# A change to a kernel

A Trainium2 kernel in Tile. Each change is traced through the code before it is run; then its result is given, and at the end why.

## The inputs

From the reference program:

~~~python
kernel_name = 'mk_xattn_seq_d4_seqx_r4_974c2d'
~~~

The reference program's inputs, by name, type and shape:

~~~text
x: float32 [4, 1024, 256]
ctx_1024: float32 [4, 77, 256]
mask_1x1xSxS_bk0: bool [1, 1, 1024, 1024]
L0_xattn_sa_wq: float32 [256, 256]
L0_xattn_sa_bq: float32 [256]
L0_xattn_sa_wk: float32 [256, 256]
L0_xattn_sa_bk: float32 [256]
L0_xattn_sa_wv: float32 [256, 256]
L0_xattn_sa_bv: float32 [256]
L0_xattn_sa_wo: float32 [256, 256]
L0_xattn_sa_bo: float32 [256]
L0_xattn_ca_wq: float32 [256, 256]
L0_xattn_ca_bq: float32 [256]
L0_xattn_ca_wk: float32 [256, 256]
L0_xattn_ca_bk: float32 [256]
L0_xattn_ca_wv: float32 [256, 256]
L0_xattn_ca_bv: float32 [256]
L0_xattn_ca_wo: float32 [256, 256]
L0_xattn_ca_bo: float32 [256]
L0_xattn_ff_w1: float32 [256, 1024]
L0_xattn_ff_b1: float32 [1024]
L0_xattn_ff_w2: float32 [1024, 256]
L0_xattn_ff_b2: float32 [256]
L0_xattn_ln1_g: float32 [256]
L0_xattn_ln1_b: float32 [256]
L0_xattn_ln2_g: float32 [256]
L0_xattn_ln2_b: float32 [256]
L0_xattn_ln3_g: float32 [256]
L0_xattn_ln3_b: float32 [256]
L1_xattn_Wq: float32 [3, 256, 256]
L1_xattn_bq: float32 [3, 256]
L1_xattn_Wk: float32 [3, 256, 256]
L1_xattn_bk: float32 [3, 256]
L1_xattn_Wv: float32 [3, 256, 256]
L1_xattn_bv: float32 [3, 256]
L1_xattn_gamma: float32 [3, 256]
L1_xattn_beta: float32 [3, 256]
L1_xattn_Wff: float32 [3, 256, 256]
L1_xattn_bff: float32 [3, 256]
L2_xattn_Wq: float32 [256, 256]
L2_xattn_bq: float32 [256]
L2_xattn_Wk: float32 [256, 256]
L2_xattn_bk: float32 [256]
L2_xattn_Wv: float32 [256, 256]
L2_xattn_bv: float32 [256]
L2_xattn_Wo: float32 [256, 256]
L2_xattn_bo: float32 [256]
L2_xattn_gamma: float32 [256]
L2_xattn_beta: float32 [256]
L3_xattn_Wq: float32 [256, 256]
L3_xattn_bq: float32 [256]
L3_xattn_Wk: float32 [256, 256]
L3_xattn_bk: float32 [256]
L3_xattn_Wv: float32 [256, 256]
L3_xattn_bv: float32 [256]
L3_xattn_ln_gamma: float32 [256]
L3_xattn_ln_beta: float32 [256]
~~~

## The kernel

This version passes the check below. Parts that the changes do not touch are left out, as marked.

~~~python
from contextlib import ExitStack
import concourse.bass as bass
import concourse.tile as tile
from concourse import mybir
from concourse._compat import with_exitstack
from concourse.bass import ts
from concourse.masks import make_identity
F32 = mybir.dt.float32
BF16 = mybir.dt.bfloat16
U8 = mybir.dt.uint8
AF = mybir.ActivationFunctionType
ALU = mybir.AluOpType
AX = mybir.AxisListType
PSUM = bass.MemoryType.PSUM
P = 128
NB, S, C, SC = 4, 1024, 256, 77
NT = S // P
NC = C // P
G = 4
# ... lines 20 to 24 left out
FEW = 32
class Heads:
    def __init__(self, dh, slot, ka, kb, vw):
        self.dh, self.slot, self.ka, self.kb, self.vw = dh, slot, ka, kb, vw
        self.J = P // slot
        self.n = G * self.J
        self.vs = dh + 1
        self.vcols = self.n * self.vs + vw - self.vs
        self.orows = P if self.J > 1 else vw
H16 = Heads(dh=16, slot=32, ka=16, kb=17, vw=32)
H4 = Heads(dh=64, slot=128, ka=97, kb=97, vw=65)
ATT = ["sa", "ca", "l1_0", "l1_1", "l1_2", "l2", "l3"]
COL_ATT = {n: 8 * i for i, n in enumerate(ATT)}
COL_LN = 8 * len(ATT)
COL_B1 = COL_LN + 12
NCOLS = COL_B1 + 8
# ... lines 41 to 50 left out
        self.cost, self.f, self.test, self.lag = cost, f, test, lag
class Steps(list):
    def add(self, cost, f, *a, test=None, lag=0.0):
        self.append(Step(cost, lambda: f(*a), test, lag))
# ... lines 55 to 62 left out
        step = self.lists[i].pop(0)
# ... lines 64 to 96 left out
        left = pump.lists[0]
        before = None
# ... lines 99 to 125 left out
        self.net, self.l, self.b = net, layer, b
# ... lines 127 to 131 left out
class Cross16(Item):
    units, cost = 2 * G, 2.4
    def start(self):
        net, l, b, h = self.net, self.l, self.b, H16
        nc, work, x = net.nc, net.work, net.x[b]
        steps = l.steps() if b == 0 else Steps()
# ... lines 138 to 149 stand in the diff
        def norm(c):
            if l.norm is None:
                self.xn = x[:, 4 * c : 4 * c + 4, :]
                return
            mv, rstd = self.mv, self.rstd
            self.xn = net.tile("F", [P, 4, C], name="xn")
# ... lines 156 to 160 left out
        def turn(c, cc):
            pt = net.p1.tile([P, 512], F32, tag="p1", name="pt")
            for i in range(4):
                nc.tensor.transpose(pt[:, ts(i, P)], self.xn[:, i, ts(cc, P)], net.ident)
            at = None if l.norm is None else COL_LN + 4 * (l.norm - 1) + cc
            g, be = (None, None) if at is None else (net.cols[:, at : at + 1], net.cols[:, at + 2 : at + 3])
# ... lines 167 to 187 stand in the diff
            step(0, norm, c, lag=3 * ln)
            step(0.5, turn, c, 0)
# ... lines 190 to 205 stand in the diff
        for i in range(4):
            nc.tensor.transpose(pm[: h.n, ts(i, P)], self.mx[:, 4 * c + i, :], net.ident)
        sh = net.tile("sh", [h.n, 512], name="sh")
        nc.scalar.copy(sh, pm[: h.n, :])
        for g in range(G):
            nc.sync.dma_start(out=self.qt[g // 2][h.dh :: h.slot, g % 2, ts(c, 512)], in_=sh[ts(g, h.J), :])
    def attend(self):
        net, l, h = self.net, self.l, H16
        nc, work = net.nc, net.work
        self.att = net.tile("D", [P, NT, C], name="att")
        for n, c in enumerate(self.cs):
            for g in range(G):
                if g == 0:
                    net.pipe.pump.until(lambda: self.halves > n)
                yield lambda: self.scores(g, c)
# ... lines 221 to 233 stand in the diff
        net.pipe.later("col", 0, lambda: self.weighted(g, c, pt))
    def weighted(self, g, c, pt):
        net, l, h = self.net, self.l, H16
# ... lines 237 to 248 stand in the diff
        nc = net.nc
        pt = net.p1.tile([P, 4, P], F32, tag="p1", name="pt")
        for i in range(4):
            nc.tensor.transpose(pt[:, i, :], ot[:, ts(i, P)], net.ident)
        by_head = pt.rearrange("p i (j s) -> p i j s", s=h.slot)
        r = net.small.tile([P, 4, h.J], F32, tag="r", name="r")
        nc.vector.reciprocal(r, by_head[:, :, :, h.dh])
        o = self.place(self.att[:, 4 * c : 4 * c + 4, :], g)
        nc.vector.tensor_tensor(
            o, by_head[:, :, :, 0 : h.dh], r.unsqueeze(3).to_broadcast([P, 4, h.J, h.dh]), ALU.mult
# ... lines 259 to 266 stand in the diff
        steps = Steps()
        step = steps.add
        def turn(c, cc):
            if c == self.cs[0] and cc == 0:
                self.aT = net.tile("C", [P, NC, S], name="aT")
            pt = net.p1.tile([P, 512], F32, tag="p1", name="pt")
# ... lines 273 to 276 left out
            pp = net.p1.tile([P, 2, C], F32, tag="p1", name="pp")
# ... lines 278 to 283 left out
        def plain(c):
            part = slice(4 * c, 4 * c + 4)
# ... lines 286 to 310 left out
class Layer16:
    def __init__(self, net, name, scale, norm=None, eps=None, has_wo=True, out=None, ff=None):
        self.net, self.name, self.has_wo = net, name, has_wo
        self.scale, self.norm, self.eps, self.out, self.ff = scale, norm, eps, out, ff
# ... lines 315 to 327 stand in the diff
            self.bv = net.small.tile([P, NC], F32, tag="bvc", name="bvc", bufs=2)
            nc.sync.dma_start(out=self.bv, in_=rows[0:C].rearrange("(cc p) -> p cc", p=P))
        self.row = net.wpool.tile([P, C], F32, tag="row", name="row", bufs=2)
        nc.gpsimd.dma_start(out=self.row, in_=(rows[C : 2 * C] if has_wo else rows[0:C]).partition_broadcast(P))
# ... lines 332 to 354 stand in the diff
        for i in range(2):
            for cc in range(NC):
                nc.tensor.matmul(
                    pv[:SC, i, :], net.ctxT[:, cc, ts(b + i, SC)], self.w["wv"][:, cc, :], start=cc == 0, stop=cc == NC - 1
                )
        nc.vector.tensor_copy(
            self.heads[:, b : b + 2, :, 0 : h.dh], pv[:SC].rearrange("p k (h d) -> p k h d", d=h.dh)
        )
# ... lines 363 to 370 stand in the diff
class Feed:
    def __init__(self, net):
        self.net = net
    def load(self):
        net, nc, t = self.net, self.net.nc, self.net.t
        self.w1 = net.tile("B", [P, NC, NF * P], name="w1")
        nc.sync.dma_start(out=self.w1, in_=t["ff_w1"].rearrange("(cc p) f -> p cc f", p=P))
        self.w2 = net.tile("B", [P, NF, C], name="w2")
        nc.sync.dma_start(out=self.w2, in_=t["ff_w2"].rearrange("(f p) o -> p f o", p=P))
        self.row = net.wpool.tile([P, C], F32, tag="row", name="row", bufs=2)
        nc.gpsimd.dma_start(out=self.row, in_=t["ff_b2"][0, :].partition_broadcast(P))
    def steps(self, b):
        net, nc, x = self.net, self.net.nc, self.net.x[b]
        s = {}
        steps = Steps()
        step = steps.add
# ... lines 387 to 389 left out
            s["hT"] = net.tile("C", [P, NC, S], name="hF")
# ... lines 391 to 398 left out
            pt = net.p1.tile([P, 512], F32, tag="p1", name="pt")
# ... lines 400 to 408 left out
            pp = net.p1.tile([P, 2, 2 * P], F32, tag="p1", name="pp")
# ... lines 410 to 422 left out
                s["pp"] = net.p1.tile([P, 2, C], F32, tag="p1", name="pp")
# ... lines 424 to 430 left out
        step(0, new, lag=8)
# ... lines 432 to 442 left out
class Layer16Self:
    scale, norm, eps, out, ff, has_wo = 0.25, 1, None, None, None, True
    def __init__(self, net, w):
        self.net, self.w = net, w
        self.bv, self.row = w["bvc"], w["bor"]
        self.nk = len(LAST)
    def block(self, i):
        return self.net.work.tile([P, G, self.nk * P], F32, tag="KA", name="KT", bufs=2)
    def steps(self):
        return []
class Self16(Cross16):
# ... lines 454 to 457 left out
    def start(self):
        net, l, b, h = self.net, self.l, self.b, H16
        nc, work, x = net.nc, net.work, net.x[b]
        n = l.nk * P
        steps = Steps()
        step = steps.add
        def new():
            self.qt = [net.tile("A", [P, 2, S], name="QT") for _ in range(2)]
            self.mx = net.small.tile([P, NT, h.n], F32, tag="mx", name="mx", bufs=2)
# ... lines 467 to 472 left out
            self.hT = net.tile("C", [P, NC, S], name="hT")
# ... lines 474 to 476 left out
            self.xn = net.tile("F", [P, 4, C], name="xn")
# ... lines 478 to 482 left out
        def query(g, c):
            pp = net.p1.tile([P, 512], F32, tag="p1", name="pp")
            for cc in range(NC):
                nc.tensor.matmul(
                    pp, l.w["wq"][:, cc, ts(g, P)], self.hT[:, cc, ts(c, 512)], start=cc == 0, stop=cc == NC - 1
                )
            nc.scalar.activation(
                self.qt[g // 2][:, g % 2, ts(c, 512)], pp, AF.Identity, bias=l.w["cqs"][:, g : g + 1]
            )
        def keys(g):
            pp = net.p1.tile([P, 512], F32, tag="p1", name="pp")
            for cc in range(NC):
                nc.tensor.matmul(pp[:, :n], l.w["wk"][:, cc, ts(g, P)], self.hT[:, cc, S - n : S], start=cc == 0, stop=False)
            row = net.key_row[:, len(LAST) * P - n :]
            nc.tensor.matmul(pp[:, :n], l.w["mark"], row, start=False, stop=True)
            at = COL_ATT["sa"] + 4 + g
            nc.scalar.activation(self.ka[:, g, :], pp[:, :n], AF.Identity, bias=net.cols[:, at : at + 1])
        def values():
            self.v, heads = net.new_v(work, h, P, l.nk, "Vc", 2)
            pv = net.p1.tile([P, l.nk, C], F32, tag="p1", name="pv")
# ... lines 503 to 509 left out
        def maxima(g, t):
            m = 4 // l.nk
            pas = [net.p1.tile([P, m, n], F32, tag="p1", name="pa") for _ in range(h.J)]
            for i in range(m):
                for j in range(h.J):
                    rows = slice(j * h.slot, j * h.slot + h.dh + 2)
                    nc.tensor.matmul(
                        pas[j][:, i, :], self.qt[g // 2][rows, g % 2, ts(t + i, P)], self.ka[rows, g, :],
                        start=True, stop=True,
                    )
            for j in range(h.J):
                nc.vector.tensor_reduce(
                    self.mx[:, t : t + m, g * h.J + j], pas[j], AX.X, ALU.max, negate=True
                )
# ... lines 524 to 530 stand in the diff
                step(0, norm, c, lag=3)
                step(0.5, turn, c, 0)
                step(0.5, turn, c, 1, lag=2)
# ... lines 534 to 540 left out
            for g in range(G):
                if g + 1 < G:
                    step(1.8, query, g + 1, c)
                for t in range(4 * c, 4 * c + 4, 4 // l.nk):
                    step(1.85, maxima, g, t, lag=2.5 if g == G - 1 else 0)
# ... lines 546 to 551 stand in the diff
        for n, c in enumerate(self.cs):
            for g in range(G):
# ... lines 554 to 558 left out
    def scores(self, g, c, k, pts):
        net, l, h = self.net, self.l, H16
        nc = net.nc
        pt = net.tile("B", [P, h.J, 512], name="PT")
        pts.append(pt)
        pbs = [net.pb.tile([P, 2, 512], F32, tag="pb", name="pb") for _ in range(2)]
        for j in range(h.J):
            rows = slice(j * h.slot, j * h.slot + h.dh + 2)
# ... lines 567 to 574 left out
    def weighted(self, g, c, pts):
        net, l, h = self.net, self.l, H16
        nc = net.nc
        po = net.p1.tile([P, 512], F32, tag="p1", name="po")
# ... lines 579 to 584 left out
        ot = net.tile("OT", [P, 512], name="OT")
        nc.vector.tensor_copy(ot, po)
        net.pipe.later("late", 1, lambda: self.normal(g, c, ot))
class LayerFew:
    scale, norm, eps, out, ff, has_wo = 0.25, 1, None, None, None, True
    def __init__(self, net, w):
        self.net, self.w = net, w
        self.bv, self.row = w["bvc"], w["bor"]
    def steps(self):
        steps = Steps()
        net, h = self.net, H16
        def close():
            room, at = net.tile("E", [P, 2 * S], name="room"), 0
            def part(n, dt=F32):
                nonlocal at
                at += n
                return room[:, at - n : at] if dt is F32 else room[:, at - n : at].bitcast(dt)
            for kind in ("wk", "wq"):
                w = self.w[kind + "c"] = part(NC * C).rearrange("p (cc c) -> p cc c", cc=NC)
                net.nc.vector.tensor_copy(
# ... lines 605 to 621 stand in the diff
    cs, units, cost = (1, 0), 4, 2.3
    def start(self):
        net, l, b, h = self.net, self.l, self.b, H16
        nc, x = net.nc, net.x[b]
        steps = l.steps() if b == 0 else Steps()
# ... lines 627 to 633 stand in the diff
            nc.gpsimd.memset(self.v[:, :, h.dh + 1 :], 0.0)
            nc.gpsimd.tensor_copy(self.v[:, :, h.dh], net.own16)
# ... lines 636 to 640 left out
            self.hT = net.tile("C", [P, NC, S], name="hT")
# ... lines 642 to 644 left out
            self.xn = net.tile("F", [P, 4, C], name="xn")
# ... lines 646 to 650 left out
        def query(e, c):
            pp = net.p1.tile([P, 512], F32, tag="p1", name="pp")
            for cc in range(NC):
                nc.tensor.matmul(
                    pp, l.w["wqc"][:, cc, ts(e, P)], self.hT[:, cc, ts(c, 512)], start=cc == 0, stop=cc == NC - 1
                )
            nc.scalar.activation(self.qt[:, e, ts(c, 512)], pp, AF.Identity, bias=net.bias16[:, e : e + 1])
        def keys():
            pp = net.p1.tile([P, 2, FEW], F32, tag="p1", name="pk")
            for e in range(2):
                for cc in range(NC):
                    nc.tensor.matmul(
                        pp[:, e, :], l.w["wkc"][:, cc, ts(e, P)], self.hT[:, cc, S - FEW : S], start=cc == 0, stop=cc == NC - 1
                    )
            for cc in range(NC):
                last = self.hT[:, cc, S - FEW : S]
                nc.gpsimd.tensor_copy(
                    l.last[:, cc, :].rearrange("p (j k) -> p j k", j=4), last.unsqueeze(1).to_broadcast([P, 4, FEW])
                )
            kz, kf = l.kz, l.kf
            sums = net.small.tile([P, 2], F32, tag="ks", name="ks", bufs=1)
            for e in range(2):
                nc.vector.scalar_tensor_tensor(
                    kz[:, e, :], pp[:, e, :], net.bias16[:, 2 + e : 3 + e], net.valid[:, 0, :], ALU.add, ALU.mult
                )
            nc.vector.tensor_reduce(sums, kz, AX.X, ALU.add)
            for e in range(2):
                nc.vector.scalar_tensor_tensor(
                    kf[:, e, :], net.valid[:, 1, :], sums[:, e : e + 1], kz[:, e, :], ALU.mult, ALU.add
                )
                nc.vector.tensor_tensor(
                    self.ka[:, e, :, :], kf[:, e, :].unsqueeze(1).to_broadcast([P, 8, FEW]),
                    net.own8.unsqueeze(2).to_broadcast([P, 8, FEW]), ALU.mult,
                )
        def values():
            pv = net.p1.tile([P, C], F32, tag="p1", name="pv")
            for cc in range(NC):
                nc.tensor.matmul(pv, l.last[:, cc, :], l.w["wv"][:, cc, :], start=cc == 0, stop=cc == NC - 1)
            by_head = pv.rearrange("p (e j s d) -> p e s j d", e=2, s=2, d=h.dh)
            out = self.v.rearrange("p (e s j) r -> p e s j r", e=2, s=2)
# ... lines 691 to 697 stand in the diff
            for e in range(2):
# ... lines 699 to 705 stand in the diff
                step(0, norm, c, lag=3)
                step(0.5, turn, c, 0)
                step(0.5, turn, c, 1, lag=2)
# ... lines 709 to 716 left out
            for t in range(4 * c, 4 * c + 4):
                step(0.9, maxima, t, lag=3 if t % 4 == 3 else 0)
# ... lines 719 to 740 stand in the diff
        for n, c in enumerate(self.cs):
# ... lines 742 to 746 left out
        net = self.net
        nc = net.nc
        pt = net.tile("B", [P, 2, 512], name="PT")
        ps = net.pb.tile([P, 2, 512], F32, tag="pb", name="pb")
# ... lines 751 to 756 left out
        nc.scalar.activation(pt, ps, AF.Exp, bias=net.masked[:, 0:1], scale=self.l.scale)
        for s in range(2):
            net.pipe.later("col", 0, lambda s=s: self.weighted(2 * e + s, c, pt[:, s, :]))
    def weighted(self, g, c, pt):
        net = self.net
        nc = net.nc
        po = net.p1.tile([P, 512], F32, tag="p1", name="po")
        nc.tensor.matmul(po, self.v[:, ts(g, 4), :].rearrange("p j r -> p (j r)"), pt, start=True, stop=True)
        ot = net.tile("OT", [P, 512], name="OT")
# ... lines 766 to 769 left out
        self.net, self.n = net, n
    def load(self):
        net = self.net
        nc, t, work = net.nc, net.t, net.work
        name = f"l1_{self.n}"
        self.w = {}
        for kind in ("wk", "wv", "wq", "wo"):
            w = self.w[kind] = (work if kind == "wk" else net.wpool).tile(
                [P, NC, C], F32, tag="wk4" if kind == "wk" else kind, name=kind, bufs=2 if kind == "wo" else 1
            )
# ... lines 780 to 788 left out
        self.bias = net.small.tile([P, 2, 2], F32, tag="qk_bias", name="qk_bias", bufs=2)
# ... lines 790 to 796 left out
        rows = net.tile("OT", [1, 2 * C], name="rows")
        nc.sync.dma_start(out=rows, in_=t["rows"][ROW[name] : ROW[name] + 1, :])
        self.rows = net.thirds(rows, 2 * C)
        self.gb = work.tile([P, 2 * C], F32, tag="gb", name="gb", bufs=2)
        nc.gpsimd.dma_start(out=self.gb, in_=t["norms"][NORM[name], :].partition_broadcast(P))
    def steps(self):
        steps = Steps()
        steps.add(0, self.load, lag=8)
# ... lines 805 to 812 left out
        net = self.net
        nc, small = net.nc, net.small
# ... lines 815 to 817 left out
        pm = net.p1.tile([P, 512], F32, tag="p1", name="pm")
# ... lines 819 to 822 left out
        self.row = small.tile([1, NB, SC], BF16, tag="crow", name="crow", bufs=1)
# ... lines 824 to 832 left out
    def keys(self, p):
        net, nc = self.net, self.net.nc
        if p == 0:
            self.kt = net.wpool.tile([P, 2, NB * SC], F32, tag="KTc", name="KTc", bufs=1)
            self.v = net.work.tile([SC, NB, C], F32, tag="Vc", name="Vc", bufs=2)
            self.blocks = net.blocks4
        pp = net.p1.tile([P, 512], F32, tag="p1", name="pp")
        out = pp[:, : NB * SC]
        for cc in range(NC):
            nc.tensor.matmul(out, self.w["wk"][:, cc, ts(p, P)], net.ctxT[:, cc, :], start=cc == 0, stop=False)
        row = self.row.rearrange("o b k -> o (b k)")
        nc.tensor.matmul(out, net.ones_rowb[0:1, :], row, start=False, stop=True)
        nc.scalar.activation(self.kt[:, p, :], out, AF.Relu, bias=self.bias[:, 1, p : p + 1])
    def values(self, b):
        net, nc = self.net, self.net.nc
        pv = net.p1.tile([P, 2, C], F32, tag="p1", name="pv")
# ... lines 849 to 860 left out
        net, l, b = self.net, self.l, self.b
        nc, work, x = net.nc, net.work, net.x[b]
        steps = l.steps() if b == 0 else Steps()
        step = steps.add
        def new():
            self.hT = net.tile("C", [P, NC, S], name="hT")
            self.qt = net.tile("A", [P, 2, S], name="QT")
            if l.n:
                self.kt = net.tile("A", [P, 2, S], name="KT")
                self.v = net.tile("D", [P, NT, C], name="V")
# ... lines 871 to 1019 left out
        def step(cost, f, *a, lag=0):
            steps.add(cost, f, *a, test=test, lag=lag)
# ... lines 1022 to 1110 left out
class Net:
# ... lines 1112 to 1114 left out
    def evac(self, out, src, scale=None, bias=None):
        nc = self.nc
        self.flip ^= 1
        if self.flip:
            if scale is None:
                nc.vector.tensor_copy(out, src)
            else:
                nc.vector.tensor_scalar(out, src, scale, bias, ALU.mult, ALU.add)
        elif scale is None:
            nc.scalar.copy(out, src)
        else:
            nc.scalar.activation(out, src, AF.Identity, bias=bias, scale=scale)
# ... lines 1127 to 1168 left out
    def norm_to_channels(self, b, k):
        nc, x = self.nc, self.x[b]
        mv = self.moments(b)
        rstd = self.rsqrt_var(mv, 1e-5)
        hT = self.work.tile([P, NC, S], F32, tag="hT", name="hT", bufs=2)
        for c in range(2):
# ... lines 1175 to 1180 left out
            at = COL_LN + 4 * (k - 1)
            self.to_channels(hT, xn, c, self.cols[:, at : at + 2], self.cols[:, at + 2 : at + 4])
        return hT
    def norm_in_place(self, b, mv, rstd, gb, c):
        nc, x = self.nc, self.x[b]
        for t in range(4 * c, 4 * c + 4):
            tmp = self.work.tile([P, C], F32, tag="tmp", name="tmp", bufs=2)
            nc.vector.scalar_tensor_tensor(
                tmp, x[:, t, :], mv[:, t, 0:1], gb[:, 0:C], ALU.subtract, ALU.mult
            )
            nc.vector.scalar_tensor_tensor(
                x[:, t, :], tmp, rstd[:, t : t + 1], gb[:, C : 2 * C], ALU.mult, ALU.add
            )
    def project_heads(self, outs, src, w, col, func):
        nc = self.nc
        n = src.shape[-1]
        for g in range(G):
# ... lines 1198 to 1211 left out
    def new_v(self, pool, h, rows, kt, tag, bufs):
        nc = self.nc
        v = pool.tile([rows, kt, h.vcols], F32, tag=tag, name=tag, bufs=bufs)
        heads = v[:, :, 0 : h.n * h.vs].rearrange("p k (h d) -> p k h d", d=h.vs)
        nc.gpsimd.memset(heads[:, :, :, h.dh : h.vs], 1.0)
# ... lines 1217 to 1229 stand in the diff
        got["cq"], got["ck"] = COL_ATT[name], COL_ATT[name] + 4
        return got
    def query(self, w, hT, func):
        qt = [self.work.tile([P, S], F32, tag="QT", name="QT", bufs=G) for _ in range(G)]
        self.project_heads(qt, hT, w["wq"], w["cq"], func)
        return qt
    def keys_values(self, h, w, hT, func):
        nc = self.nc
        kt = [self.work.tile([P, S], F32, tag="KT", name="KT", bufs=G) for _ in range(G)]
# ... lines 1239 to 1254 left out
    def shift(self, mp, qt):
        nc = self.nc
        for c in range(2):
            pt = self.p1.tile([P, 512], F32, tag="p1", name="pm")
            for i in range(4):
                nc.tensor.transpose(pt[:, ts(i, P)], mp[:, 4 * c + i, :], self.ident)
            nc.vector.tensor_tensor(qt[:, ts(c, 512)], qt[:, ts(c, 512)], pt, ALU.add)
# ... lines 1262 to 1393 left out
    def few_keys(self, pool):
# ... lines 1395 to 1398 left out
        pm = self.p1.tile([P, 512], F32, tag="p1", name="pm")
# ... lines 1400 to 1409 left out
        nc.vector.tensor_reduce(n, v[:, 0, :], AX.X, ALU.add)
        nc.vector.reciprocal(n, n)
        nc.vector.tensor_scalar(v[:, 1, :], pm[:, 0:FEW], 0.0, n[:, 0:1], ALU.not_equal, ALU.mult)
# ... lines 1413 to 1420 stand in the diff
        nc.vector.tensor_reduce(
# ... lines 1422 to 1431 stand in the diff
        for s in range(2):
            nc.vector.tensor_copy(
# ... lines 1434 to 1443 stand in the diff
            cx = self.small.tile([SC, C], F32, tag="cx", name="cx", bufs=2)
# ... lines 1445 to 1450 left out
    def load_x(self, b):
        self.nc.sync.dma_start(out=self.x[b], in_=self.t["x"][b].rearrange("(t p) c -> p t c", p=P))
    def first_norm(self, pool):
        mv = self.moments(0)
        rstd = self.rsqrt_var(mv, 1e-5)
        hT = self.x[NB - 1].rearrange("p t c -> p (t c)").rearrange("p (cc s) -> p cc s", cc=NC)
        for c in (1, 0):
            xn = pool.tile([P, 4, C], F32, tag="xn", name="xn", bufs=2)
            self.normal(xn, self.x[0], mv, rstd, c)
            for cc in range(NC):
                self.turn_normal(hT, xn, 1, c, cc)
# ... lines 1462 to 1468 stand in the diff
        w["bor"] = self.wpool.tile([P, C], F32, tag="row", name="row", bufs=2)
        nc.gpsimd.dma_start(out=w["bor"], in_=rows[C : 2 * C].partition_broadcast(P))
        if few:
            return w
        one = self.small.tile([1, 16], F32, tag="one16", name="one16", bufs=1)
        nc.gpsimd.memset(one, 1.0)
        at = w["cq"]
        w["cqs"] = self.small.tile([P, G], F32, tag="cqs", name="cqs", bufs=1)
        nc.gpsimd.tensor_copy(w["cqs"], self.cols[:, at : at + G])
        for j in range(h.J):
            p = j * h.slot + h.dh + 1
            nc.gpsimd.dma_start(out=w["cqs"][p : p + 1, :], in_=one[:, 0:G])
        w["mark"] = self.small.tile([1, P], BF16, tag="mark", name="mark", bufs=1)
        nc.gpsimd.memset(w["mark"], 0.0)
        nc.gpsimd.memset(w["mark"][:, h.dh + 1 :: h.slot], 1.0)
        return w
    def branch(self, out):
        nc, tc = self.nc, self.tc
        with tc.tile_pool(name="begin", bufs=1) as pool:
            raw = pool.tile([P, NT, S], U8, tag="rawk", name="rawk")
            for i in range(2):
                part = slice(4 * i, 4 * i + 4)
# ... lines 1491 to 1495 left out
            kind = self.mask_kind(pool, raw)
# ... lines 1497 to 1499 left out
        def asked(i):
            return nc.values_load(
                kind[0:1, i : i + 1], min_val=0, max_val=1,
# ... lines 1503 to 1537 stand in the diff
            masks = []
            for name in ("mask", "maskT"):
                m = pool.tile([P, NT, S], BF16, tag=name, name=name)
# ... lines 1541 to 1545 left out
            def prepare(b):
                hT = self.norm_to_channels(b, 1)
                qt = self.query(w, hT, AF.Identity)
                return (qt, *self.keys_values(H16, w, hT, AF.Identity))
# ... lines 1550 to 1556 stand in the diff
        nc = self.nc
        out = self.work.tile([3, n], BF16, tag="thirds", name="thirds", bufs=2)
        left = row
        rest = self.tile("OT", [1, n], name="rest")
        for i in range(3):
            part = self.tile("OT", [1, n], BF16, name="third")
            nc.vector.tensor_copy(part, left)
            nc.sync.dma_start(out=out[i : i + 1, :], in_=part)
            if i < 2:
                nc.vector.tensor_tensor(rest, left, part, ALU.subtract)
                left = rest
        return out
    def rest(self, first, out):
# ... lines 1570 to 1576 stand in the diff
            self.blocks4.append(ka)
        layers = first + [
            (Cross16, Layer16(self, "ca", 0.25, norm=2, ff=Feed(self))),
            (Cross4, Layer4(self, 0)),
            (Self4, Layer4(self, 1)),
            (Self4, Layer4(self, 2)),
            (Cross16, Layer16(self, "l2", 1.0 / 16.0, eps=1e-5)),
            (Cross16, Layer16(self, "l3", 0.25, eps=1e-6, has_wo=False, out=out)),
        ]
        self.pipe.run([item(self, layer, b) for item, layer in layers for b in range(NB)])
# ... lines 1587 to 1683 left out
~~~

## The check

Each version is built for the chip and then run in the instruction-level simulator with its race detector on. The run must end, and the outputs must be finite and agree with the reference within bounds. A version can fail by a data race, a semaphore race, a deadlock, NaN or inf, wrong values, a read of memory that it has not written, or a refusal by the build. The simulator fills memory that was never written with NaN and refuses most reads of bytes that still belong to an earlier tile. Tile gives a tile its slot at its first write; tiles of one tag take their slots in the order in which the code first writes them, while other ready work may be reordered; a deadlock over slots is found when the kernel is built.

## Change 1, to the kernel above

~~~diff
--- before.py
+++ after.py
@@ -138,12 +138,15 @@
         step = steps.add
         def new():
             self.hT = net.tile("C", [P, NC, S], name="hT")
-            self.qt = [net.tile("A", [P, 2, S], name="QT") for _ in range(2)]
+            self.qt = net.tile("A", [P, 2, S], name="QT")
+            self.sh = net.tile("SH", [P, 2, 512], BF16, name="SH")
             self.mx = net.small.tile([P, NT, h.n], F32, tag="mx", name="mx", bufs=2)
-            self.ka = l.block(b % 2)
-            for j in range(h.J):
-                rows = slice(j * h.slot, (j + 1) * h.slot)
-                nc.gpsimd.tensor_copy(self.ka[rows, :, j, :], l.kt[rows, :, ts(b, SC)])
+            self.ka = net.work.tile([P, 2, 4, SC], F32, tag="KA", name="KA", bufs=2)
+            for e in range(2):
+                nc.gpsimd.tensor_tensor(
+                    self.ka[:, e, :, :], l.kt[:, e, ts(b, SC)].unsqueeze(1).to_broadcast([P, 4, SC]),
+                    net.own4.unsqueeze(2).to_broadcast([P, 4, SC]), ALU.mult,
+                )
             if l.norm is not None:
                 self.mv = net.moments(b)
                 self.rstd = net.rsqrt_var(self.mv, 1e-5)
@@ -167,21 +170,25 @@
             net.evac(self.hT[:, cc, ts(c, 512)], pt, g, be)
         def residual_bias():
             nc.gpsimd.tensor_tensor(x, x, l.row.unsqueeze(1).to_broadcast([P, NT, C]), ALU.add)
-        def query(g, c):
+        def query(e, c):
             pp = net.p1.tile([P, 512], F32, tag="p1", name="pp")
             for cc in range(NC):
                 nc.tensor.matmul(
-                    pp, l.w["wq"][:, cc, ts(g, P)], self.hT[:, cc, ts(c, 512)], start=cc == 0, stop=cc == NC - 1
-                )
-            at = l.w["cq"] + g
-            nc.scalar.activation(
-                self.qt[g // 2][:, g % 2, ts(c, 512)], pp, AF.Identity, bias=net.cols[:, at : at + 1]
-            )
-        def maxima(g, t):
-            pa = net.p1.tile([P, h.J, P], F32, tag="p1", name="pa")
-            out = pa[:, :, 0:SC]
-            nc.tensor.matmul(out, self.qt[g // 2][:, g % 2, ts(t, P)], self.ka[:, g, :, :], start=True, stop=True)
-            nc.vector.tensor_reduce(self.mx[:, t, ts(g, h.J)], out, AX.X, ALU.max, negate=True)
+                    pp, l.w["wq"][:, cc, ts(e, P)], self.hT[:, cc, ts(c, 512)], start=cc == 0, stop=cc == NC - 1
+                )
+            nc.scalar.activation(self.qt[:, e, ts(c, 512)], pp, AF.Identity, bias=net.bias16[:, l.at + e : l.at + e + 1])
+        def maxima(e, t):
+            pas = [net.p1.tile([P, 4, SC], F32, tag="p1", name="pa") for _ in range(2)]
+            for i in range(2):
+                rows = slice(64 * i, 64 * i + 64)
+                nc.tensor.matmul(
+                    pas[i], self.qt[rows, e, ts(t, P)], self.ka[rows, e, :, :], start=True, stop=True
+                )
+            for i in range(2):
+                out = self.mx[:, t, :].rearrange("p (j g) -> p j g", j=4)[:, 2 * i : 2 * i + 2, 2 * e : 2 * e + 2]
+                nc.vector.tensor_reduce(
+                    out, pas[i].rearrange("p (j s) k -> p j s k", s=2), AX.X, ALU.max, negate=True
+                )
         ln = l.norm is not None
         step(0, new, lag=8 * ln)
         for c in range(2):
@@ -190,16 +197,30 @@
             step(0.5, turn, c, 1, lag=2)
             if c == 1:
                 step(0, residual_bias)
-            step(1.8, query, 0, c)
-            for g in range(G):
-                if g + 1 < G:
-                    step(1.8, query, g + 1, c)
+            for e in range(2):
+                step(1.8, query, e, c)
+            for e in range(2):
                 for i in range(4):
-                    step(0.52, maxima, g, 4 * c + i, lag=1.5 if (g, i) == (G - 1, 3) else 0)
-            step(0.5, self.shift, c)
+                    step(0.55, maxima, e, 4 * c + i, lag=3 if (e, i) == (1, 3) else 0)
+            step(0.3, self.shift, c)
             step(0, self.have_half)
         return steps
     def shift(self, c):
+        net, h = self.net, H16
+        nc = net.nc
+        m = self.mx[:, 4 * c : 4 * c + 4, :].rearrange("p t (j g) -> p t j g", j=4)
+        m3, rest = net.m3[c], net.rest16[c]
+        parts = [m3.rearrange("p t (j r) -> p t j r", j=4)[:, :, :, i : 3 * G : 3] for i in range(3)]
+        left = rest.rearrange("p t (j g) -> p t j g", j=4)
+        nc.vector.tensor_copy(parts[0], m)
+        nc.vector.tensor_tensor(left, m, parts[0], ALU.subtract)
+        nc.vector.tensor_copy(parts[1], left)
+        nc.vector.tensor_tensor(parts[2], left, parts[1], ALU.subtract)
+        pm = net.p1.tile([P, 512], BF16, tag="p1", name="pm")
+        for i in range(4):
+            nc.tensor.transpose(pm[:, ts(i, P)], m3[:, i, :], net.identb)
+        net.evac(self.sh[:, c, :], pm)
+    def shift_by_row(self, c):
         net, h = self.net, H16
         nc = net.nc
         pm = net.p1.tile([P, 512], F32, tag="p1", name="pm")
@@ -221,13 +242,19 @@
     def scores(self, g, c):
         net, h = self.net, H16
         nc = net.nc
+        e, s = g // 2, g % 2
         pt = net.tile("B", [SC, h.J, 512], name="PT")
         pbs = [net.pb.tile([P, 2, 512], F32, tag="pb", name="pb") for _ in range(2)]
         for j in range(h.J):
-            rows = slice(j * h.slot, j * h.slot + h.kb)
+            rows = slice(32 * j, 32 * j + 32)
             nc.tensor.matmul(
-                pbs[j // 2][:SC, j % 2, :], self.ka[rows, g, j, :], self.qt[g // 2][rows, g % 2, ts(c, 512)],
-                start=True, stop=True,
+                pbs[j // 2][:SC, j % 2, :], self.ka[rows, e, 2 * (j % 2) + s, :], self.qt[rows, e, ts(c, 512)],
+                start=True, stop=False,
+            )
+        for j in range(h.J):
+            rows = slice(32 * j, 32 * j + 3 * G)
+            nc.tensor.matmul(
+                pbs[j // 2][:SC, j % 2, :], net.pick16[rows, g, :], self.sh[rows, c, :], start=False, stop=True
             )
         for i in range(2):
             nc.scalar.activation(pt[:, 2 * i : 2 * i + 2, :], pbs[i][:SC], AF.Exp, scale=self.l.scale)
@@ -237,12 +264,12 @@
         nc = net.nc
         po = net.p1.tile([P, 512], F32, tag="p1", name="po")
         for j in range(h.J):
-            col = (g * h.J + j) * h.vs
+            col = self.head(g, j) * h.vs
             nc.tensor.matmul(
                 po[ts(j, h.slot), :], l.v[:, self.b, col : col + h.vw], pt[:, j, :], start=True, stop=True
             )
         ot = net.tile("OT", [P, 512], name="OT")
-        nc.vector.tensor_copy(ot, po)
+        net.evac(ot, po)
         net.pipe.later("late", 1, lambda: self.normal(g, c, ot))
     def normal(self, g, c, ot):
         net, h = self.net, H16
@@ -259,8 +286,12 @@
         )
         if g == G - 1:
             self.ended += 1
+    @staticmethod
+    def head(g, j):
+        return 8 * (g // 2) + 2 * j + g % 2
     def place(self, att, g):
-        return att[:, :, ts(g, 64)].rearrange("p i (j d) -> p i j d", d=H16.dh)
+        e, s = g // 2, g % 2
+        return att[:, :, ts(e, P)].rearrange("p i (j s d) -> p i s j d", s=2, d=H16.dh)[:, :, s]
     def end(self):
         net, l, b = self.net, self.l, self.b
         nc, x = net.nc, net.x[b]
@@ -315,13 +346,22 @@
     def load(self):
         net, name, has_wo = self.net, self.name, self.has_wo
         nc, t = net.nc, net.t
-        w = self.w = {"cq": COL_ATT[name], "ck": COL_ATT[name] + 4}
-        for kind, width in [("wk", 512), ("wv", C), ("wq", 512)] + ([("wo", C)] if has_wo else []):
+        w = self.w = {}
+        self.at = COL_ATT[name] // 2
+        for kind in ["wk", "wv", "wq"] + (["wo"] if has_wo else []):
             w[kind] = (
-                net.tile("F", [P, NC, width], name="wk") if kind == "wk"
-                else net.wpool.tile([P, NC, width], F32, tag=kind, name=kind, bufs=2 if kind == "wo" else 1)
-            )
-            nc.sync.dma_start(out=w[kind], in_=t[f"{name}_{kind}"].rearrange("(cc p) o -> p cc o", p=P))
+                net.tile("F", [P, NC, C], name="wk") if kind == "wk"
+                else net.wpool.tile([P, NC, C], F32, tag=kind, name=kind, bufs=2 if kind == "wo" else 1)
+            )
+            src = t[f"{name}_{kind}"].rearrange("(cc p) o -> p cc o", p=P)
+            if kind in ("wq", "wk"):
+                for cc in range(NC):
+                    nc.sync.dma_start(
+                        out=w[kind][:, cc, :].rearrange("p (h d) -> p h d", d=H16.dh),
+                        in_=src[:, cc, :].rearrange("p (h r) -> p h r", r=H16.slot)[:, :, 0 : H16.dh],
+                    )
+            else:
+                nc.sync.dma_start(out=w[kind], in_=src)
         rows = t["rows"][ROW[name], :]
         self.bv = None
         if has_wo:
@@ -332,23 +372,16 @@
         if name in NORM:
             self.gb = net.work.tile([P, 2 * C], F32, tag="gb", name="gb", bufs=2)
             nc.gpsimd.dma_start(out=self.gb, in_=t["norms"][NORM[name], :].partition_broadcast(P))
-        self.kt = net.wpool.tile([P, G, NB * SC], F32, tag="KTc", name="KTc", bufs=1)
+        self.kt = net.wpool.tile([P, 2, NB * SC], F32, tag="KTc", name="KTc", bufs=1)
         self.v, self.heads = net.new_v(net.work, H16, SC, NB, "Vc", 2)
-    def block(self, i):
-        net = self.net
-        if len(net.blocks) <= i:
-            ka = net.work.tile([P, G, H16.J, SC], F32, tag="KA", name="KA", bufs=2)
-            net.nc.gpsimd.memset(ka, 0.0)
-            net.blocks.append(ka)
-        return net.blocks[i]
-    def keys(self, g):
+    def keys(self, e):
         net, nc = self.net, self.net.nc
         pp = net.p1.tile([P, 512], F32, tag="p1", name="pp")
         out = pp[:, : NB * SC]
         for cc in range(NC):
-            nc.tensor.matmul(out, self.w["wk"][:, cc, ts(g, P)], net.ctxT[:, cc, :], start=cc == 0, stop=cc == NC - 1)
-        at = self.w["ck"] + g
-        nc.scalar.activation(self.kt[:, g, :], out, AF.Identity, bias=net.cols[:, at : at + 1])
+            nc.tensor.matmul(out, self.w["wk"][:, cc, ts(e, P)], net.ctxT[:, cc, :], start=cc == 0, stop=cc == NC - 1)
+        at = self.at + 2 + e
+        nc.scalar.activation(self.kt[:, e, :], out, AF.Identity, bias=net.bias16[:, at : at + 1])
     def values(self, b):
         net, nc, h = self.net, self.net.nc, H16
         pv = net.p1.tile([P, 2, C], F32, tag="p1", name="pv")
@@ -363,8 +396,8 @@
     def steps(self):
         steps = Steps()
         steps.add(0, self.load, lag=6)
-        for g in range(G):
-            steps.add(1.05, self.keys, g)
+        for e in range(2):
+            steps.add(1.05, self.keys, e)
         for b in range(0, NB, 2):
             steps.add(1.75, self.values, b)
         return steps
@@ -524,7 +557,7 @@
         def shift(c):
             part = self.mx[:, 4 * c : 4 * c + 4, :]
             nc.vector.tensor_scalar(part, part, -FLOOR, None, ALU.min)
-            self.shift(c)
+            self.shift_by_row(c)
         step(0, new, lag=8 if b else 0)
         for c in self.cs:
             if b:
@@ -546,6 +579,8 @@
             step(0.5, shift, c)
             step(0, self.have_half)
         return steps
+    def place(self, att, g):
+        return att[:, :, ts(g, 64)].rearrange("p i (j d) -> p i j d", d=H16.dh)
     def attend(self):
         net, l = self.net, self.l
         self.att = net.tile("D", [P, NT, C], name="att")
@@ -605,17 +640,13 @@
                     w.rearrange("p cc (h d) -> p (cc h) d", d=h.dh),
                     self.w[kind].rearrange("p cc (h r) -> p (cc h) r", r=h.slot)[:, :, 0 : h.dh],
                 )
-            self.pick = part(256, BF16).rearrange("p (g n) -> p g n", g=G)[0 : 3 * h.n]
+            self.pick = part(256, BF16).rearrange("p (g n) -> p g n", g=G)
             net.nc.vector.tensor_copy(
-                self.pick.rearrange("p g (j k) -> p (g j) k", j=4), net.part.unsqueeze(2).to_broadcast([3 * h.n, h.n, FEW])
+                self.pick.rearrange("p g (j k) -> p (g j) k", j=4), net.part.unsqueeze(2).to_broadcast([P, h.n, FEW])
             )
             self.last = part(256).rearrange("p (cc n) -> p cc n", cc=NC)
-            self.identb = part(64, BF16)
-            net.nc.vector.tensor_copy(self.identb, net.ident)
             self.kz = part(64).rearrange("p (e k) -> p e k", e=2)
             self.kf = part(64).rearrange("p (e k) -> p e k", e=2)
-            self.left = [part(64).rearrange("p (t n) -> p t n", t=4) for _ in range(2)]
-            self.m3 = [part(96, BF16).rearrange("p (t k n) -> p t k n", t=4, k=3) for _ in range(2)]
         steps.add(0, close)
         return steps
 class SelfFew(Cross16):
@@ -627,7 +658,7 @@
         step = steps.add
         def new():
             self.qt = net.tile("A", [P, 2, S], name="QT")
-            self.sh = net.tile("A", [3 * h.n, 2, 512], BF16, name="SH")
+            self.sh = net.tile("SH", [P, 2, 512], BF16, name="SH")
             self.mx = net.small.tile([P, NT, h.n], F32, tag="mx", name="mx", bufs=2)
             self.ka = net.work.tile([P, 2, 8, FEW], F32, tag="KA", name="KF", bufs=2)
             self.v = net.work.tile([P, h.n, h.slot], F32, tag="Vc", name="Vf", bufs=2)
@@ -691,7 +722,7 @@
             for e in range(2):
                 for s in range(2):
                     nc.vector.tensor_tensor(
-                        out[:, e, s, :, 0 : h.dh], by_head[:, e, s], net.own4.unsqueeze(2).to_broadcast([P, 4, h.dh]), ALU.mult
+                        out[:, e, s, :, 0 : h.dh], by_head[:, e, s], net.slot4.unsqueeze(2).to_broadcast([P, 4, h.dh]), ALU.mult
                     )
         def maxima(t):
             pa = net.p1.tile([P, h.n, FEW], F32, tag="p1", name="pa")
@@ -699,7 +730,8 @@
                 nc.tensor.matmul(
                     pa[:, ts(e, 8), :], self.qt[:, e, ts(t, P)], self.ka[:, e, :, :], start=True, stop=True
                 )
-            nc.vector.tensor_reduce(self.mx[:, t, :], pa, AX.X, ALU.max, negate=True)
+            out = self.mx[:, t, :].rearrange("p (j g) -> p g j", j=4)
+            nc.vector.tensor_reduce(out, pa.rearrange("p (g j) k -> p g j k", j=4), AX.X, ALU.max, negate=True)
         step(0, new, lag=8 if b else 0)
         for c in self.cs:
             if b:
@@ -719,22 +751,6 @@
             step(0.3, self.shift, c)
             step(0, self.have_half)
         return steps
-    def shift(self, c):
-        net, h = self.net, H16
-        nc = net.nc
-        m = self.mx[:, 4 * c : 4 * c + 4, :]
-        m3, left = self.l.m3[c], self.l.left[c]
-        nc.vector.tensor_copy(m3[:, :, 0, :], m)
-        nc.vector.tensor_tensor(left, m, m3[:, :, 0, :], ALU.subtract)
-        nc.vector.tensor_copy(m3[:, :, 1, :], left)
-        nc.vector.tensor_tensor(m3[:, :, 2, :], left, m3[:, :, 1, :], ALU.subtract)
-        pm = net.p1.tile([3 * h.n, 512], BF16, tag="p1", name="pm")
-        for i in range(4):
-            nc.tensor.transpose(pm[:, ts(i, P)], m3[:, i, :, :].rearrange("p k n -> p (k n)"), self.l.identb)
-        nc.vector.tensor_copy(self.sh[:, c, :], pm)
-    def place(self, att, g):
-        e, s = g // 2, g % 2
-        return att[:, :, ts(e, P)].rearrange("p i (j s d) -> p i s j d", s=2, d=H16.dh)[:, :, s]
     def attend(self):
         net = self.net
         self.att = net.tile("D", [P, NT, C], name="att")
@@ -1217,13 +1233,14 @@
         if h.vw > h.vs:
             nc.gpsimd.memset(v[:, :, h.n * h.vs : h.vcols], 0.0)
         return v, heads
-    def load_attention(self, name, has_wo):
+    def load_attention(self, name, has_wo, tag):
         nc, t = self.nc, self.t
         got = {}
         kinds = [("wk", 512), ("wv", C), ("wq", 512)] + ([("wo", C)] if has_wo else [])
+        both = self.work.tile([P, 2, NC, 512], F32, tag=tag, name="wqk", bufs=self.TAGS[tag][1])
         for kind, width in kinds:
-            w = self.wpool.tile(
-                [P, NC, width], F32, tag="KTc" if kind == "wk" else kind, name=kind, bufs=2 if kind == "wo" else 1
+            w = both[:, int(kind == "wq")] if width == 512 else self.wpool.tile(
+                [P, NC, width], F32, tag=kind, name=kind, bufs=2 if kind == "wo" else 1
             )
             nc.sync.dma_start(out=w, in_=t[f"{name}_{kind}"].rearrange("(cc p) o -> p cc o", p=P))
             got[kind] = w
@@ -1413,8 +1430,12 @@
     def orders(self, pool):
         nc, h, small = self.nc, H16, self.small
         quarters = self.ident.rearrange("p (j r) -> p j r", r=32)
-        own4 = self.own4 = small.tile([P, 4], F32, tag="own4", name="own4", bufs=1)
+        own4 = self.slot4 = small.tile([P, 4], F32, tag="slot4", name="slot4", bufs=1)
         nc.vector.tensor_reduce(own4, quarters, AX.X, ALU.add)
+        self.own4 = small.tile([P, 4], F32, tag="own4", name="own4", bufs=1)
+        nc.vector.tensor_reduce(
+            self.own4, self.ident.rearrange("p (i q d) -> p q i d", i=2, q=4), AX.XY, ALU.add
+        )
         self.own16 = small.tile([P, h.n], F32, tag="own16", name="own16", bufs=1)
         nc.vector.tensor_copy(self.own16.rearrange("p (g j) -> p g j", j=4), own4.unsqueeze(1).to_broadcast([P, 4, 4]))
         self.own8 = small.tile([P, 8], F32, tag="own8", name="own8", bufs=1)
@@ -1422,10 +1443,22 @@
             self.own8.rearrange("p (s j) -> p s j", j=4),
             quarters.rearrange("p j (s d) -> p s j d", d=h.dh), AX.X, ALU.add,
         )
-        self.part = small.tile([3 * h.n, h.n], F32, tag="part", name="part", bufs=1)
+        self.part = small.tile([P, h.n], F32, tag="part", name="part", bufs=1)
         nc.vector.tensor_reduce(
-            self.part, self.ident[0 : 3 * h.n, 0 : 3 * h.n].rearrange("p (k n) -> p n k", k=3), AX.X, ALU.add
+            self.part.rearrange("p (g j) -> p g j", j=4),
+            quarters[:, :, 0 : 3 * G].rearrange("p j (g k) -> p g j k", k=3), AX.X, ALU.add,
         )
+        part4 = pool.tile([P, G], F32, tag="part4", name="part4")
+        nc.vector.tensor_reduce(part4, self.part.rearrange("p (g j) -> p g j", j=4), AX.X, ALU.add)
+        self.pick16 = small.tile([P, G, SC], BF16, tag="pick16", name="pick16", bufs=1)
+        nc.vector.tensor_copy(self.pick16, part4.unsqueeze(2).to_broadcast([P, G, SC]))
+        self.identb = small.tile([P, P], BF16, tag="identb", name="identb", bufs=1)
+        nc.vector.tensor_copy(self.identb, self.ident)
+        self.m3, self.rest16 = [], []
+        for c in range(2):
+            self.m3.append(small.tile([P, 4, P], BF16, tag=f"m3{c}", name="m3", bufs=1))
+            nc.gpsimd.memset(self.m3[c], 0.0)
+            self.rest16.append(small.tile([P, 4, h.n], F32, tag=f"rest{c}", name="rest16", bufs=1))
         sel = pool.tile([P, 2, P], F32, tag="sel", name="sel")
         nc.gpsimd.memset(sel, 0.0)
         pb = self.p1.tile([P, 512], F32, tag="p1", name="pm")
@@ -1434,10 +1467,10 @@
                 sel[:, s, ts(s, 64)].rearrange("p (j d) -> p j d", d=16), quarters[:, :, 0:16]
             )
             nc.tensor.matmul(
-                pb[:, 0:4], sel[:, s, :], self.cols[:, COL_ATT["sa"] + s : COL_ATT["sa"] + 8 : 2], start=s == 0, stop=s == 1
-            )
-        self.bias16 = small.tile([P, 4], F32, tag="bias16", name="bias16", bufs=1)
-        nc.vector.tensor_copy(self.bias16, pb[:, 0:4])
+                pb[:, 0 : COL_LN // 2], sel[:, s, :], self.cols[:, s:COL_LN:2], start=s == 0, stop=s == 1
+            )
+        self.bias16 = small.tile([P, COL_LN // 2], F32, tag="bias16", name="bias16", bufs=1)
+        nc.vector.tensor_copy(self.bias16, pb[:, 0 : COL_LN // 2])
     def context(self):
         nc = self.nc
         for b in range(NB):
@@ -1462,7 +1495,7 @@
         return hT
     def l0_weights(self, few):
         nc, h = self.nc, H16
-        w = self.load_attention("sa", True)
+        w = self.load_attention("sa", True, "B" if few else "E")
         rows = self.t["rows"][ROW["sa"], :]
         w["bvc"] = self.small.tile([P, NC], F32, tag="bvc", name="bvc", bufs=2)
         nc.gpsimd.dma_start(out=w["bvc"], in_=rows[0:C].rearrange("(cc p) -> p cc", p=P))
@@ -1503,35 +1536,38 @@
                 skip_runtime_bounds_check_because="the result of a comparison is 0 or 1",
             )
         with tc.If(asked(0) > 0) as branch:
-            w = self.l0_weights(True)
-            for b in range(1, NB - 1):
-                self.load_x(b)
-            self.pipeline([(SelfFew, LayerFew(self, w))], out)
+            self.pipeline(self.few_layer, out)
         with branch.Else():
             with tc.If(asked(1) > 0) as general:
-                w = self.l0_weights(False)
-                for b in range(1, NB):
-                    self.load_x(b)
                 with tc.tile_pool(name="work_g", bufs=1) as self.work:
+                    w = self.l0_weights(False)
+                    for b in range(1, NB):
+                        self.load_x(b)
                     self.l0_self_general(w)
-                self.pipeline([], out)
+                self.pipeline(lambda: [], out)
             with general.Else():
-                w = self.l0_weights(False)
-                for b in range(1, NB - 1):
-                    self.load_x(b)
-                self.pipeline([(Self16, Layer16Self(self, w))], out)
+                self.TAGS = dict(self.TAGS, OT=(2, 2))
+                self.pipeline(self.short_layer, out)
+    def few_layer(self):
+        w = self.l0_weights(True)
+        for b in range(1, NB - 1):
+            self.load_x(b)
+        return [(SelfFew, LayerFew(self, w))]
+    def short_layer(self):
+        w = self.l0_weights(False)
+        for b in range(1, NB - 1):
+            self.load_x(b)
+        return [(Self16, Layer16Self(self, w))]
     def pipeline(self, first, out):
         self.pipe = Pipe()
         with self.tc.tile_pool(name="work", bufs=1) as self.work:
             with self.tc.manual_schedule(engines={mybir.EngineType.PE}):
-                self.rest(first, out)
+                self.rest(first(), out)
     def l0_self_general(self, w):
         nc, t = self.nc, self.t
         rows = self.work.tile([1, 2 * C], F32, tag="rows", name="rows")
         nc.sync.dma_start(out=rows, in_=t["rows"][ROW["sa"] : ROW["sa"] + 1, :])
         w = dict(w, bv=rows[:, 0:C], bo=rows[:, C : 2 * C])
-        self.identb = self.work.tile([P, P], BF16, tag="identb", name="identb")
-        nc.vector.tensor_copy(self.identb, self.ident)
         self.ones_row = self.work.tile([1, P], F32, tag="ones_row", name="ones_row")
         nc.gpsimd.memset(self.ones_row, 1.0)
         with self.tc.tile_pool(name="masks", bufs=1) as pool:
@@ -1550,7 +1586,7 @@
             def attend(b, ready):
                 return self.self_attention(H16, *ready, 0.25, *masks)
             self.staged(prepare, attend, lambda b, att: self.add_projected(b, att, w))
-    TAGS = {"A": (8, 4), "B": (8, 4), "C": (8, 2), "D": (8, 2), "E": (8, 1), "F": (4, 1), "OT": (2, 3), "sh": (2, 1)}
+    TAGS = {"A": (8, 4), "B": (8, 4), "C": (8, 2), "D": (8, 2), "E": (8, 1), "F": (4, 1), "OT": (2, 3), "sh": (2, 1), "SH": (2, 2)}
     def tile(self, tag, shape, dt=F32, name=None):
         return self.work.tile(shape, dt, tag=tag, name=name, bufs=self.TAGS[tag][1])
     def thirds(self, row, n):
@@ -1570,7 +1606,7 @@
         nc = self.nc
         self.ones_rowb = self.work.tile([3, P], BF16, tag="ones_rowb", name="ones_rowb")
         nc.gpsimd.memset(self.ones_rowb, 1.0)
-        self.blocks, self.blocks4 = [], []
+        self.blocks4 = []
         for i in range(2):
             ka = self.work.tile([P, 2, 2, SC], F32, tag=f"KA4{i}", name="KA4")
             nc.gpsimd.memset(ka, 0.0)
~~~

### Trace

1. Hunks in order.
- Cross16.start/new: `qt` becomes one "A" tile, new "SH" tile, `ka` [P,2,4,77] in tag KA.
- query/maxima: packed index e, two p1 tiles with 64-row matmuls, `mx` in (j g) order.
- shift: bf16 thirds in `net.m3`, `rest16`; the old body becomes `shift_by_row`.
- scores: two matmuls per PSUM bank, with `pick16`. weighted/head/place: new head order, evac by `evac`.
- Layer16.load/keys: packed wq, wk; `kt` [P,2,308]; bias from `bias16`.
- Self16: `shift_by_row`, own `place`. LayerFew/SelfFew: `pick` over 128 rows, "SH" tag, `slot4`, inherited shift.
- load_attention: wq and wk in one work tile, tag "B" or "E".
- orders: `own4`, `part`, `pick16`, `identb`, `m3`, `bias16` of 28 columns.
- branch/pipeline: weights loaded inside the work pool; in the short branch `OT=(2, 2)`. TAGS gains SH; `self.blocks` goes.

2. Head order. Packed head 8e+2j+s sits in block e at partitions 32j+16s+d. `own4` sums ident over "(i q d)", so own4[p,q]=1 for (p//16)%4==q. For rows 32j..32j+31 in scores, `2 * (j % 2) + s` selects s: j=0,s=1 gives q=1, partitions 16..31; j=3,s=0 gives q=2, partitions 96..111, and (96//16)%4=2. `head(g, j)` gives the same number, so v agrees. `place` puts it at column 128e+32j+16s = 16*(8e+2j+s). The last v slice is 255..286, inside vcols = 272+15 = 287.

3. Maxima. i=0 reads rows 0..63, i=1 rows 64..127, each writing 4*77=308 fp32 into its own p1 tile. Can two row tiles meet in one bank? The Trainium skill's PSUM page says that different row tiles must not share one at once; `pas = [... for _ in range(2)]` gives separate tiles, so they do not. q=2*(j%2)+s goes to mx[j=2i+q//2, g=2e+s]. All 16 entries are filled over e=0,1 and i=0,1.

4. Shift. `[:, :, :, i : 3 * G : 3]` gives columns 0,3,6,9, then 1,4,7,10, then 2,5,8,11: four each. Columns 12..31 of each quarter are zero by `nc.gpsimd.memset(self.m3[c], 0.0)`. The transpose is bf16 to a bf16 PSUM tile with bf16 `identb`, unit step and even length. Row 32j+3g+k of `sh` holds third k. `part4[p,g]` is 1 where p%32 is in 3g..3g+2, so `pick16[rows, g, :]` on 12 rows adds exactly the negated maximum.

5. Accumulation in scores. j=0..3 write four distinct banks (two tiles of two banks) with start=True. Then the bf16 matmul of the same j adds with start=False in the same bank from the same row start 32j. No other start falls in that bank between the two, so no written bits are lost, and both writes come from one row tile.

6. SelfFew. `pick[p, g, (j k)]` is part[p, 4g+j], 1 for rows 32j+3g..+2, matching the inherited shift. Its maxima now store "p (j g) -> p g j", matching too. The two lines that consume `pick` are left out. Room total: 512+512+256+256+64+64=1664 of 2048 words. The reads of `own4` turned to `slot4` keep the old meaning, and `own16` takes the local name bound to slot4.

7. bias16. sel maps row 32j+d of column 2i+s to partition 64s+16j+d. For "ca", COL_ATT=8 gives at=4; column at+e=4+e reads cols 8+2e+s, the query bias of g=2e+s. Keys at at+2+e read 12+2e+s. Output width 56/2=28 matches the tile. The call site of `orders` is left out; the old If bodies do not hold it.

8. Weight loads. Source [128,16,32] cut to 0:16 gives 16-element contiguous runs, destination [128,16,16]; shapes agree. `both` is 2*2*512*4=8192 bytes, the size of B and of E. In the few branch B is last read by `close`, before later PT tiles need the slot. In the general branch a work pool is open before `l0_weights(False)`; its total cannot be formed.

9. Slots of SH and KA. Both have two buffers, each item that uses one naming its tile in `new` and last reading it in its scores. Item 2 waits for item 0, whose scores come earlier on PE. This is the depth of `mx` as well, so no cycle shows here.

10. OT with two slots. `self.TAGS = dict(self.TAGS, OT=(2, 2))` sets the instance attribute that `tile` reads as `self.TAGS[tag][1]`, so every OT tile of the short branch shares two slots. Most users take `ot` one at a time: written in weighted, read by later transposes, released in order. But what of a user that needs several at once? Layer4.load has `rows = net.tile("OT", [1, 2 * C], name="rows")`, then `self.rows = net.thirds(rows, 2 * C)`.

11. Hand run of `thirds` in the short branch. The DMA `out=rows` is the first write of rows: slot 0. At i=0, `nc.vector.tensor_copy(part, left)` is the first write of part 0: slot 1. The DMA reads part 0. `rest` was named earlier by `rest = self.tile("OT", ...)` but has no slot, since a slot comes at the first write. That write is `nc.vector.tensor_tensor(rest, left, part, ALU.subtract)`, with left=rows. It needs a third slot, while both slots are held by its own two inputs. Rows cannot be released before this read ends, and neither can part 0.

12. Could another order free one? No: both holders are operands of the very instruction that waits, so no reordering helps. With the former three buffers it took slot 2, and at i=1 the new part took a freed slot while `rest` was updated in place; three was the exact minimum. In the few and general branches OT still has three, as the dict is changed only in the last Else.

13. Is the code reached when built? `self.pipeline(self.short_layer, out)` calls `rest`, whose layers hold `(Cross4, Layer4(self, 0))` and two more; `steps.add(0, self.load, lag=8)` runs load for each. The If arms are all traced, whatever the mask of the inputs. So the cycle is in the built program even if the data take another branch.

14. Weighing. The arithmetic, banks and head maps close. Space is not fully countable; the printed changes shrink KTc and wq while adding SH and small tiles, so a refusal remains possible but unsupported. The self-wait over the two OT slots is certain on every schedule. The forecast is a deadlock over slots, found at build, at the subtraction in `thirds` in the short branch.

Verdict before the run: it deadlocks (chance of passing: 4 in 100).

### Result

The version deadlocked.

~~~text
DeadlockException: Deadlock detected!
Tile gb_57045 (needed by I-57046, InstDMACopy from kernel.py::817) is waiting for a slot of tag 'gb' (without tag= or offset=, a tile's tag is its name) of pool 'work' (bufs=2); all of that tag's slots are held by gb_51114, gb_53197.
Tile wk_53162 (needed by I-53163, InstDMACopy from kernel.py::799) is waiting for a slot of tag 'wk4' of pool 'work' (bufs=1); all of that tag's slots are held by wk_51079.
Tile qk_bias_57020 (needed by I-57021, InstDMACopy from kernel.py::809) is waiting for a slot of tag 'qk_bias' (without tag= or offset=, a tile's tag is its name) of pool 'small' (bufs=2); all of that tag's slots are held by qk_bias_51089, qk_bias_53172.
Tile wv_53165 (needed by I-53166, InstDMACopy from kernel.py::804) is waiting for a slot of tag 'wv' (without tag= or offset=, a tile's tag is its name) of pool 'weights' (bufs=1); all of that tag's slots are held by wv_51082.
Tile wo_53170 (needed by I-53171, InstDMACopy from kernel.py::804) is waiting for a slot of tag 'wo' (without tag= or offset=, a tile's tag is its name) of pool 'weights' (bufs=2); all of that tag's slots are held by wo_48553, wo_51087.
Tile row_64172 (needed by I-64173, InstDMACopy from kernel.py::371) is waiting for a slot of tag 'row' (without tag= or offset=, a tile's tag is its name) of pool 'weights' (bufs=2); all of that tag's slots are held by row_49807, row_61435.
Tile wq_53167 (needed by I-53168, InstDMACopy from kernel.py::799) is waiting for a slot of tag 'wq' (without tag= or offset=, a tile's tag is its name) of pool 'weights' (bufs=1); all of that tag's slots are held by wq_51084.
Tile rest_51102 (needed by I-51106, InstTensorTensor from kernel.py::1602) is waiting for a slot of tag 'OT' of pool 'work' (bufs=2); all of that tag's slots are held by rows_51099, third_51103.
If the tiles on a line above must be live at the same time, raise bufs= for their tag or give some of them another tag.
[cut]
~~~

## Trying a fix

Steps 10 to 12 found it: `rest_51102` of `I-51106` waits on tag `OT` (bufs=2), held by its operands `rows_51099` and `third_51103`. The repair must fit two slots; subtracting into `row` keeps `OT=(2, 2)` and its saving. The message is cut.

~~~diff
--- before.py
+++ after.py
@@ -1594,5 +1594,4 @@
         out = self.work.tile([3, n], BF16, tag="thirds", name="thirds", bufs=2)
         left = row
-        rest = self.tile("OT", [1, n], name="rest")
         for i in range(3):
             part = self.tile("OT", [1, n], BF16, name="third")
@@ -1600,6 +1599,5 @@
             nc.sync.dma_start(out=out[i : i + 1, :], in_=part)
             if i < 2:
-                nc.vector.tensor_tensor(rest, left, part, ALU.subtract)
-                left = rest
+                nc.vector.tensor_tensor(left, left, part, ALU.subtract)
         return out
     def rest(self, first, out):
~~~

The subtraction no longer takes a slot, so rows and one third are the most that `thirds` needs at once. The printed caller does not read `rows` again; a left-out caller might. Two slots must also carry each `ot` held until its late `normal`, and a crossing with `thirds` could close another cycle through PE order and the p1 slots. SBUF space is not countable either. Passing is somewhat more likely than not. Chance of passing: 66 in 100.

The patched version passed the check.

The pass confirms that, with `rest` gone, `thirds` can be ordered on two slots when the short branch is built, and that the feared p1 cycle and lack of space do not arise; the patched version was not run on a chip. The patch cures the fault and keeps `OT=(2, 2)`. It gives up the caller's row, which the subtraction now overwrites; that no left-out caller reads it again is a guess. Restoring three buffers in the last `Else` would match the three slots that `thirds` needs, but it gives up the saving of `OT=(2, 2)`, without which the short branch does not fit in SBUF.

## Why change 1 failed

Tile gives a slot at the first write, and an operand holds its slot until the instruction that reads it has run. So an instruction that first writes a tile needs a slot beyond those of its operands of the same tag. Before the change, `TAGS` gave OT three slots in every branch, which is what `thirds` needed. The other printed waits, for later loads, likely follow from this one.

On a chip. The build stops while the instructions are being ordered, so no program exists and nothing reaches a chip.

The trace in hindsight. The forecast was right, with the right cause. Steps 10 and 11 decided it, and both hold. Step 10's "Most users take `ot` one at a time" rests partly on left-out pipeline lines, as does step 9 on SH and KA; steps 6 and 7 say that the use of `pick` and the call of `orders` are left out. The patched version keeps SH, KA, the head maps and the two OT slots, and it passes, which settles the doubts about slots and step 14's doubt about space for that version. The values are checked only in the branch that the inputs take, and the printed parts do not tell which that is, so the use of `pick` in the few branch may not have been run.

To carry over. When a change lowers the buffer count of a shared tag, find every helper that draws from it and count the tiles live at each first write, the operands of that instruction included. Here `thirds` needed three, though only one branch had the count lowered; a result written over an operand that is not read again needs no slot of its own.
